# A change to a kernel

A Trainium2 kernel in raw Bass. Each change is traced through the code before it is run; then its result is given, and at the end why.

## The inputs

From the reference program:

~~~python
kernel_name = 'mk_macaron_d1_jaxref_r4_a49bb4'
_drawn_inputs = setup_inputs
def setup_inputs(seed: int=0):
    np.random.seed(seed)
    _w = jnp.asarray
    def _L0_attn_setup():
        import jax, jax.numpy as jnp
        import numpy as np
        B, T, D, H = (4, 512, 256, 16)
        HD = D // H
        EPS = 1e-05
        NEG = 10000000000.0
        key = jax.random.key(seed)
        k1, k2, k3 = jax.random.split(key, 3)
        return {'target': jax.random.normal(k1, (B, T, D), dtype=jnp.float32), 'w_qkv': jax.random.normal(k2, (D, 3 * D), dtype=jnp.float32) * 0.02, 'w_proj': jax.random.normal(k3, (D, D), dtype=jnp.float32) * (0.02 / np.sqrt(24.0)), 'b_proj': jnp.zeros((D,), dtype=jnp.float32), 'ln_gamma': jnp.ones((D,), dtype=jnp.float32), 'ln_beta': jnp.zeros((D,), dtype=jnp.float32)}
    _L0_attn_in = _L0_attn_setup()
    def _L0_ffn_setup():
        import jax, jax.numpy as jnp
        import numpy as np
        B, T, D_IN, D_OUT = (4, 512, 256, 256)
        N_EXPERTS, N_ACTIVE = (8, 2)
        key = jax.random.key(seed)
        k1, k2, k3, k4, k5 = jax.random.split(key, 5)
        s_in = 1.0 / np.sqrt(D_IN)
        x = jax.random.normal(k1, (B, T, D_IN), dtype=jnp.float32)
        w_router = jax.random.uniform(k2, (N_EXPERTS, D_IN), jnp.float32, -s_in, s_in)
        b_router = jax.random.uniform(k3, (N_EXPERTS,), jnp.float32, -s_in, s_in)
        w_experts = jax.random.uniform(k4, (N_EXPERTS, D_OUT, D_IN), jnp.float32, -s_in, s_in)
        b_experts = jax.random.uniform(k5, (N_EXPERTS, D_OUT), jnp.float32, -s_in, s_in)
        return {'x': x, 'w_router': w_router, 'b_router': b_router, 'w_experts': w_experts, 'b_experts': b_experts}
    _L0_ffn_in = _L0_ffn_setup()
    _d = {'L0_attn_target': _L0_attn_in['target'], 'L0_attn_w_qkv': _L0_attn_in['w_qkv'], 'L0_attn_w_proj': _L0_attn_in['w_proj'], 'L0_attn_b_proj': _L0_attn_in['b_proj'], 'L0_attn_ln_gamma': _L0_attn_in['ln_gamma'], 'L0_attn_ln_beta': _L0_attn_in['ln_beta'], 'L0_ffn_w_router': _L0_ffn_in['w_router'], 'L0_ffn_b_router': _L0_ffn_in['b_router'], 'L0_ffn_w_experts': _L0_ffn_in['w_experts'], 'L0_ffn_b_experts': _L0_ffn_in['b_experts']}
    _x0 = _d['L0_attn_target']
    _d['L0_attn_target'] = jax.random.normal(jax.random.fold_in(jax.random.key(seed), 1), (4, 1024, 256), dtype=_x0.dtype)
    del _x0
    return _d
def setup_inputs(seed=0):
    import zlib
    import numpy as np
    out = dict(_drawn_inputs(seed))
    spreads = {'L0_attn_b_proj': (0.0, 0.1),
     'L0_attn_ln_gamma': (1.0, 0.2),
     'L0_attn_ln_beta': (0.0, 0.1)}
    factors = {'L0_attn_w_qkv': 8.0, 'L0_attn_w_proj': 8.0}
    for name, (base, spread) in spreads.items():
        noise = np.random.default_rng([zlib.crc32(name.encode()), seed]).standard_normal(out[name].shape)
        drawn = base * np.exp(spread * noise) if base else spread * noise
        out[name] = jnp.asarray(drawn.astype(out[name].dtype))
    for name, factor in factors.items():
        out[name] = (out[name] * factor).astype(out[name].dtype)
    return out
~~~

## The kernel

This version passes the check below. Parts that the changes do not touch are left out, as marked.

~~~python
from contextlib import ExitStack
import concourse.bass as bass
import numpy as np
from concourse import mybir
F32 = mybir.dt.float32
F32R = mybir.dt.float32r
BF16 = mybir.dt.bfloat16
ALU = mybir.AluOpType
ACT = mybir.ActivationFunctionType
AX = mybir.AxisListType
ds = bass.ds
P = 128
BATCH, SEQ, D = 4, 1024, 256
TOK = BATCH * SEQ
# ... lines 15 to 17 left out
HEADS, HD = 16, 16
CH = 512
TPC = CH // P
NCH = TOK // CH
# ... lines 22 to 26 left out
SLOT = 32
SCALE = HD ** -0.5
MASKED = -1.0e30
ROWS = 6 * HD
# ... lines 31 to 41 left out
def at(events):
    return max(events, 0) + CREDIT if isinstance(events, int) else events + CREDIT
# ... lines 44 to 81 left out
        s.before = sb("before", [P, TPC * NE, NE])
# ... lines 83 to 115 left out
def ffn(nc, s, ctx, a, first):
# ... lines 117 to 128 left out
    if first:
# ... lines 130 to 135 left out
        q.consts, q.bias_zero, q.bias_step, q.bias_placed = once("consts"), once("bias_zero"), once("bias_step"), once("bias_placed")
# ... lines 137 to 144 left out
    q.ffn_bank, q.combined, q.x_ready = sem("ffn_bank"), sem("combined"), sem("x_ready")
    q.apart = sem("apart")
    if first:
        q.st2, q.aggr2, q.std2, q.rstd2, q.norm2 = sem("st2"), sem("aggr2"), sem("std2"), sem("rstd2"), sem("norm2")
        q.xh2_ready, q.turned2, q.hi2_ready, q.lo2_ready = sem("xh2_ready"), sem("turned2"), sem("hi2_ready"), sem("lo2_ready")
        q.v_bank, q.v_ready, q.qk_bank = sem("v_bank"), sem("v_ready"), sem("qk_bank")
        q.qk_hi, q.qk_rest, q.qk_mid, q.qk_lo = sem("qk_hi"), sem("qk_rest"), sem("qk_mid"), sem("qk_lo")
# ... lines 152 to 210 left out
    last_slot = NCH if first else NCH - 1
# ... lines 212 to 218 left out
    def takes_first(c, n):
        return first and isinstance(c, int) and c == NCH - 1 and n < FIRST[0] // TPC
    def exists(c):
        return not isinstance(c, int) or 0 <= c < NCH
# ... lines 223 to 264 left out
    def ring_wait(pe, c, i):
        if i >= 4:
            pe.wait_ge(q.combined, at(32 * c + 2 * (i - 3) if exists(c) else 32 * NCH))
# ... lines 268 to 273 left out
    def sync(sp):
        if first:
# ... lines 276 to 291 left out
            load_x(2, 2, NCH)
# ... lines 293 to 296 left out
        def load_attention(m, par):
# ... lines 298 to 301 left out
            for h in range(DK):
                rows = s.att_rec[h * KT:(h + 1) * KT, cols].unsqueeze(1).broadcast_to([KT, HD, CH])
                sp.dma_start(rec[par][:, h, :], rows).then_inc(loaded, 16)
        def store_parts(m):
            for j in range(4):
                dst = (s.q_parts, s.k_parts)[j // 2]
                sp.wait_ge(q.qk_lo, at(4 * m + j + 1))
                sp.dma_start(dst[:, (j % 2) * P:(j % 2 + 1) * P, ds(CH * m, CH)].rearrange("a p n -> p a n"),
                             part[j][:]).then_inc(q.stored[j], 16)
        def slot(c, par, nth):
            if first:
                if isinstance(c, int) and c == NCH:
                    sp.wait_ge(q.ffn_bank, at(16 * NCH))
                    a.load(sp, Group(0, 1))
                if isinstance(c, int) and c == NCH - 2:
                    for j in range(4):
                        sp.wait_ge(q.stored[j], at(16 * (SEQ // CH)))
                    a.load(sp, Group(0, 0))
                if exists(c - 1):
                    store_parts(c - 1)
            else:
                if exists(c + 3):
                    load_attention(c + 3, 1 - par)
                sp.wait_ge(q.x_ready, at(TPC * c + TPC))
                sp.dma_start(s.out[:, tiles(c), :], s.xs[:, tiles(c), :]).then_inc(q.written, 16)
        if not first:
            def lead(early, block):
                if (early, block) == (1, 0):
                    sp.wait_ge(a.v_copied, at(NG))
                    for u in range(3):
                        sp.wait_ge(a.stored[u], at(16 * GH * HGS))
                        sp.wait_ge(a.rec_stored[u], at(16 * GH * HGS))
                    load_attention(0, 0)
                    load_attention(1, 1)
                if (early, block) == (0, -1):
                    load_attention(2, 0)
            a.sync(sp, lead)
        slots(sp, slot)
        if first:
            sp.wait_ge(q.later_in, 16 * 4)
        else:
            sp.wait_ge(q.written, at(16 * NCH))
    def gpsimd(pool):
        if first:
            pool.memset(s.ident[:], 0.0).then_inc(q.consts, 1)
            pool.memset(s.before[:], 1.0).then_inc(q.consts, 1)
            pool.memset(s.eps[:], EPS).then_inc(q.consts, 1)
            pool.wait_ge(q.consts, 3)
            pool.affine_select(out=s.ident[:], in_=s.ident[:], compare_op=ALU.not_equal, fill=1.0, base=0,
                               pattern=[[-1, P]], channel_multiplier=1).then_inc(q.consts, 1)
            pool.memset(s.bias_rows[:], 0.0).then_inc(q.bias_zero, 1)
            before = s.before[:].rearrange("p (t e) f -> p t e f", e=NE)
            pool.affine_select(out=before, in_=before, compare_op=ALU.is_gt, fill=0.0, base=0,
                               pattern=[[0, TPC], [1, NE], [-1, NE]], channel_multiplier=0).then_inc(q.consts, 1)
        def clear_masks():
            for par in range(2):
                pool.memset(mask[par][:], 0.0).then_inc(q.mask_zero, 1)
        def add_tiles(c, which):
            for t in which:
                pool.wait_ge(q.combined, at(8 * (TPC * c + t) + 8))
                pool.sem_inc(q.apart, 1)
                pool.tensor_tensor(s.xs[:, row(c, t), :].rearrange("p a d -> p (a d)"), acc[t % 2][0][:],
                                   acc[t % 2][1][:], ALU.add).then_inc(q.x_ready, 1)
        def low_parts(m):
            for j in range(4):
                pool.wait_ge(q.qk_mid, at(4 * m + j + 1))
                pool.tensor_tensor(part[j][:, 2, :], rest[j % 2][:], part[j][:, 1, :],
                                   ALU.subtract).then_inc(q.qk_lo, 1)
        def add_bias(m):
            pool.wait_ge(q.resid_ready, at(m + 1))
            pool.wait_ge(q.xa_ready, at(2 * m))
            wide = s.bproj[:].unsqueeze(1).broadcast_to([P, TPC, D])
            pool.tensor_tensor(residb[:], resid[:], wide, ALU.add).then_inc(q.resid_bias, 1)
        def shift_x(m):
            pool.wait_ge(q.x2_ready, at(m))
            pool.sem_inc(q.apart, 1)
            pool.tensor_tensor(xb[:], s.xs[:, tiles(m), :], s.beta[:].unsqueeze(1).broadcast_to([P, TPC, D]),
                               ALU.add).then_inc(q.x_shifted, 1)
        def affine_add(m):
            pool.wait_ge(q.y_ready, at(m + 1))
            pool.tensor_tensor(yg[:], yn[:], s.gamma[:].unsqueeze(1).broadcast_to([P, TPC, D]),
                               ALU.mult).then_inc(q.scaled, 1)
            pool.wait_ge(q.scaled, at(m + 1))
            pool.wait_ge(q.x_shifted, at(m + 1))
            pool.sem_inc(q.apart, 1)
            pool.tensor_tensor(s.xs[:, tiles(m), :], yg[:], xb[:], ALU.add).then_inc(q.x2_ready, 1)
        def slot(c, par, nth):
# ... lines 389 to 394 stand in the diff
                    a.ready_group0(pool)
            else:
                if exists(c + 2):
                    affine_add(c + 2)
                add_tiles(c, (0, 1))
                if exists(c + 3):
                    add_bias(c + 3)
                    shift_x(c + 3)
                add_tiles(c, (2, 3))
        if first:
            clear_masks()
        else:
            def lead(early, block):
                if (early, block) == (0, 1):
                    clear_masks()
                if (early, block) == (1, 4):
                    pool.wait_ge(a.expd, at(a.nexp * (NG - 2)))
                    shift_x(0)
                    add_bias(0)
                if (early, block) == (0, 3):
                    add_bias(1)
                if (early, block) == (0, 4):
                    shift_x(1)
            a.gpsimd(pool, lead)
            add_bias(2)
            shift_x(2)
        slots(pool, slot)
        if first:
            pool.wait_ge(q.qk_bank, at(4 * NCH))
    def scalar(act):
        def weights_hi(banks):
            for k in banks:
                act.wait_ge(q.w_turned, k + 1)
                if k == 0:
                    src, dst = ring[0][:, 0:DK * NE], s.wr[0][:].rearrange("p k e -> p (k e)")
                else:
                    n, half = divmod(k - 1, DK)
                    src, dst = ring[k % 4][:], s.we[0][:, half, n * CH:(n + 1) * CH]
                act.activation(dst, src, ACT.Copy).then_inc(q.w_hi, 1)
        def split_hi(m, par):
            act.wait_ge(q.turned, at(m + 1))
            act.wait_ge(q.ffn_bank, at(16 * (m - 1)))
            for h in range(DK):
                act.activation(xt[par][0][:, h, :], pt[h][:], ACT.Copy).then_inc(q.hi_ready, 1)
        def logits_out(m):
            act.wait_ge(q.router_done, at(m + 1))
            act.wait_ge(q.logits_turned, at(m))
            act.activation(logits_t[:], pr[0:NE, :], ACT.Identity, bias=s.brouter[:, 0:1]).then_inc(q.logits_ready, 1)
        def mask_out(m, par):
            act.wait_ge(q.mask_turned, at(m + 1))
            act.wait_ge(q.bias_done, at(2 * (m - 1)))
            act.activation(mask_t[par][:], pr_b[:], ACT.Copy).then_inc(q.maskt_ready, 1)
        def bias_out(c, pair):
            act.wait_ge(q.bias_done, at(2 * c + pair + 1))
            act.wait_ge(q.combined, at(8 * (TPC * (c - 1) + 2 * pair + 2)))
            act.activation(ybias[pair][:].rearrange("p t d -> p (t d)"), pb[:], ACT.Copy).then_inc(q.bias_ready, 1)
        def spread(m):
            act.wait_ge(q.xh_ready, at(m))
            inverse_std(act, m, mv, std, ln, q.normed_aggr, q.std_done, q.rstd_done)
        def norm(m):
            act.wait_ge(q.norm_ready, at(m + 1))
            act.wait_ge(q.turned, at(m))
            act.sem_inc(q.apart, 1)
            normalize(act, xh, xs_tile(m), lambda t, n: ln[:, t, n:n + 1], q.xh_ready)
        def norm2(m):
            inverse_std(act, m, mv2, std2, s.ln2[:, tiles(m), :], q.aggr2, q.std2, q.rstd2)
            act.wait_ge(q.norm2, at(m + 1))
            act.wait_ge(q.turned2, at(m))
            act.sem_inc(q.apart, 1)
            normalize(act, xh2, xs_tile(m), ln2_of(m), q.xh2_ready)
        def split2(m):
            act.wait_ge(q.turned2, at(m + 1))
            act.wait_ge(q.v_bank, at(2 * m))
            act.wait_ge(q.qk_bank, at(4 * m))
            act.wait_ge(q.lo2_ready, at(m))
            for h in range(DK):
                last = act.activation(xt2r[0][:, h, :], pt[h][:], ACT.Copy)
            last.then_inc(q.hi2_ready, 1)
        def v_out(m):
            for pair in range(2):
                act.wait_ge(q.v_bank, at(2 * m + pair + 1))
# ... lines 476 to 497 left out
        def slot(c, par, nth):
# ... lines 499 to 526 left out
        if first:
# ... lines 528 to 533 left out
            act.wait_ge(q.consts, 3)
# ... lines 535 to 572 left out
        if first:
            for j in range(4):
                act.wait_ge(q.stored[j], at(16 * NCH))
    def tensor(pe):
        def turn(m):
# ... lines 578 to 580 left out
            elif isinstance(m, int):
                pe.wait_ge(q.xa_ready, at(2 * min(m + 2, NCH)))
# ... lines 583 to 608 left out
        def experts(c, par, t, which=range(4)):
            for n in which:
                ring_wait(pe, c, 4 * t + n)
                pair_product(ring[n][:], s.we, slice(n * CH, (n + 1) * CH), xt[par], slice(t * P, (t + 1) * P),
                             False).then_inc(q.ffn_bank, 1)
                if (t, n) == (TPC - 1, 2) and exists(c + 1):
                    turn_mask(c + 1, 1 - par)
                if takes_first(c, n):
                    if (t, n) == (0, 0):
                        pe.wait_ge(a.consts, at(2))
                        pe.wait_ge(q.maskt_ready, at(NCH))
                    a.first_scores(pe, FIRST[0] // TPC * t + n, FIRST[0] // TPC * t + n + 1)
        def turn2(m):
            pe.wait_ge(q.xh2_ready, at(m + 1))
            pe.wait_ge(q.lo_ready, at(2 * min(m + 3, NCH) if isinstance(m, int) else 2 * (m + 3)))
            pe.wait_ge(q.v_ready, at(2 * m))
            transpose_chunk(pt, xh2).then_inc(q.turned2, 1)
        def values(m):
            pe.wait_ge(q.lo2_ready, at(m + 1))
            for pair in range(2):
# ... lines 629 to 632 left out
                last.then_inc(q.v_bank, 1)
# ... lines 634 to 639 left out
        def project(m, par, pairs=(0, 1)):
            pe.wait_ge(q.att_ready, at(m + 1))
            pe.wait_ge(q.lo_ready, at(2 * (m - 1) if not isinstance(m, int) or m > 1 else 0))
# ... lines 643 to 650 left out
        def slot(c, par, nth):
            if not first and exists(c + 2):
                project(c + 2, par)
            if first and isinstance(c, int) and c == 0:
# ... lines 655 to 670 left out
            if first and not exists(c):
                pe.wait_ge(q.bias_ready, at(2 * NCH))
                pe.wait_ge(q.qk_rest, at(4 * (NCH - 1)))
# ... lines 674 to 707 left out
        if first:
            pe.wait_ge(q.consts, 4)
# ... lines 710 to 737 left out
        if first:
            pe.wait_ge(q.v_ready, at(2 * NCH))
            pe.wait_ge(q.qk_rest, at(4 * NCH))
    def vector(dve):
# ... lines 742 to 761 left out
        def norm(m):
            if first and isinstance(m, int) and m <= 2:
# ... lines 764 to 809 left out
        def combine(c, par, t):
            done = 8 * (TPC * c + t)
            for n in range(4):
                dve.wait_ge(q.ffn_bank, at(16 * c + 4 * t + n + 1))
# ... lines 814 to 829 left out
        def qk_rests(m):
            for j in range(4):
                dve.wait_ge(q.qk_hi, at(4 * m + j + 1))
                dve.wait_ge(q.qk_lo, at(4 * m + j - 1))
                dve.tensor_tensor(rest[j % 2][:], ring[j][:], part[j][:, 0, :], ALU.subtract).then_inc(q.qk_rest, 1)
        def attended(m, par, nth):
            dve.wait_ge((q.num_loaded0, q.num_loaded1)[par], at(16 * 3 * (nth + 1)))
# ... lines 837 to 849 left out
        def slot(c, par, nth):
# ... lines 851 to 863 left out
            if not first and exists(c + 3):
                attended(c + 3, 1 - par, nth + 1 + par)
# ... lines 866 to 880 left out
        if first:
# ... lines 882 to 884 left out
            dve.wait_ge(q.consts, 5)
            dve.sem_inc(q.apart, 1)
            dve.tensor_copy(s.ident_b[:], s.ident[:]).then_inc(q.consts, 1)
# ... lines 888 to 967 left out
def attention(nc, s, ctx):
# ... lines 969 to 971 left out
    nexp = sum(len(u) for u in eunits)
    nmax = len(munits) + 1
    early = 14
    nkb = len(keys)
    half_blocks = CH // P
    assert nmax % 3 == 0
    offset = s.behind_v
    def sb(name, shape, dt=F32):
        nonlocal offset
        here, size = offset, int(np.prod(shape[1:])) * (2 if dt == BF16 else 4)
        offset += -(-size // 32) * 32
        return nc.alloc_sbuf_tensor_at(f"b_{name}", shape, dt, offset=here)
    a = Signals()
    a.every = every = []
    def sem(name):
        every.append(ctx.enter_context(nc.semaphore(f"b_{name}")))
        return every[-1]
    assert (NG - 1) % 3 == 0
    qs, ks, vs = [None] * 3, [None] * 3, [None] * 2
    for u in (1, 2):
        qs[u], ks[u] = sb(f"qs{u}", [MROWS, GH, SEQ], BF16), sb(f"ks{u}", [MROWS, GH, SEQ], BF16)
    turned = sb("turned", [GH * KT, P])
    turned_rest = sb("turned_rest", [GH * KT, P])
    mparts = [sb(f"mparts{u}", [GH * KT, 3, P], BF16) for u in range(3)]
    probs = [sb("probs0", [P, GH, CH])]
    vs[1] = sb("vs1", [P, KT, GH, SLOT])
    probs += [sb(f"probs{n}", [P, GH, CH]) for n in range(1, 4)]
    oev = [sb(f"oev{u}", [P, SEQ]) for u in range(2)]
    den = [sb(f"den{u}", [P, SEQ // SLOT]) for u in range(3)]
    rcp = [sb(f"rcp{u}", [P, SEQ // SLOT]) for u in range(3)]
    vs[0] = sb("vs0", [P, KT, GH, SLOT])
    qs[0], ks[0] = sb("qs0", [MROWS, GH, SEQ], BF16), sb("ks0", [MROWS, GH, SEQ], BF16)
    neg1 = [sb(f"neg1{u}", [P, GH, KT]) for u in range(3)]
    neg2 = [sb(f"neg2{u}", [P, GH, KT - CH // P]) for u in range(3)]
    below = sb("below", [P, CH], BF16)
    masked_b = below[:, CH - P:CH]
    a.es = es = s.banks[0:3]
    a.ms = ms = s.banks[3:6]
    a.os = os_ = s.banks[6:8]
    consts, vones = sem("consts"), sem("vones")
    loaded = [sem(f"loaded{u}") for u in range(3)]
    mplaced = [sem(f"mplaced{u}") for u in range(3)]
    stored = [sem(f"stored{u}") for u in range(3)]
    den_placed = [sem(f"den_placed{u}") for u in range(3)]
    mscore, mread = sem("mscore"), sem("mread")
    mfinal, mpart = sem("mfinal"), sem("mpart")
    escore, expd, kept, summed = sem("escore"), sem("expd"), sem("kept"), sem("summed")
    apart = sem("apart")
    rec_stored = [sem(f"rec_stored{u}") for u in range(3)]
    v_copied, o_copied, inverted = sem("v_copied"), sem("o_copied"), sem("inverted")
    def slots(slot):
        for g in range(NG):
            slot(Group(0, 0) + g)
    def exists(g):
        return not isinstance(g.n, int) or 0 <= g.n < NG
    def lead_step(lead, g, block):
        if isinstance(g.n, int) and g.n >= NG - 2:
            lead(NG - 1 - g.n, block)
    def stream(g):
        rest = [(g + 1, n) for n in range(early, len(munits))] if exists(g + 1) else []
        new = [(g + 2, n) for n in range(early)] if exists(g + 2) else []
        turn = [(g + 1, None)] if exists(g + 1) else []
        return rest + new[:3] + turn + new[3:]
    first_stream = ([(Group(0, 0), n) for n in range(len(munits))] + [(Group(0, 1), n) for n in range(3)] + [(Group(0, 0), None)]
                    + [(Group(0, 1), n) for n in range(3, early)])
    def place(g, n):
        return nmax + early + nmax * g.n + n, (early + n) % 3
    def exp_bank(g, unit):
        return (nexp * g.u + unit) % 3
    unit0 = [sum(len(u) for u in eunits[:b]) for b in range(nkb + 1)]
    sel_blocks = [b for b, (j, half, start, width) in enumerate(keys) if half * CH + start == j * P]
    def load(sp, g):
        sp.wait_ge(escore, at(nexp * (g.n - 2)))
        head, tok = (g.n % HGS) * (GH * HD), (g.n // HGS) * SEQ
        for part, (piece, reps) in enumerate(PARTS):
            q_src = s.q_parts[part, ds(head, GH * HD), ds(tok, SEQ)].rearrange("(c r) n -> r c n", r=HD)
            for a in range(reps):
                sp.dma_start(qs[g.u][piece + a:ROWS:6, :, :], q_src).then_inc(loaded[g.u], 16)
                k_src = s.k_parts[a, ds(head, GH * HD), ds(tok, SEQ)].rearrange("(c r) n -> r c n", r=HD)
                sp.dma_start(ks[g.u][piece + a:ROWS:6, :, :], k_src).then_inc(loaded[g.u], 16)
# ... lines 1052 to 1070 stand in the diff
        pe.wait_ge(mread, at(position - 2))
        if n is None:
            pe.wait_ge(mfinal, at(g.n + 1))
            nc.tensor.transpose(ms[bank][0:GH * KT, 0:P], neg1[g.u][:].rearrange("p c i -> p (c i)"),
                                s.ident[:]).then_inc(mscore, 1)
            return
        if n == 0:
            pe.wait_ge(loaded[g.u], at(16 * 12 * (g.turn + 1)))
        i, lo, width, heads, diagonal = munits[n]
        for a, c in enumerate(heads):
            last = nc.tensor.matmul(ms[bank][:, a * width:(a + 1) * width], qs[g.u][0:ROWS, c, i * P:(i + 1) * P],
                                    ks[g.u][0:ROWS, c, lo:lo + width], start=True, stop=True)
        last.then_inc(mscore, 1)
    def max_read(dve, entry, position, bank):
        g, n = entry
        dve.wait_ge(mscore, at(position + 1))
        if n is None:
            t, r, m = turned, turned_rest, mparts[g.u]
            dve.tensor_copy(t[:], ms[bank][0:GH * KT, 0:P]).then_inc(mread, 1)
            dve.wait_ge(mread, at(position + 1))
            if not (isinstance(g.turn, int) and g.turn == 0):
                dve.wait_ge(mplaced[g.u], at(16 * 3 * g.turn))
            dve.tensor_copy(m[:, 0, :], t[:]).then_inc(mpart, 1)
            dve.wait_ge(mpart, at(5 * g.n + 1))
            dve.tensor_tensor(r[:], t[:], m[:, 0, :], ALU.subtract).then_inc(mpart, 1)
            dve.wait_ge(mpart, at(5 * g.n + 2))
            dve.tensor_copy(m[:, 1, :], r[:]).then_inc(mpart, 1)
            dve.wait_ge(mpart, at(5 * g.n + 3))
            dve.tensor_tensor(m[:, 2, :], r[:], m[:, 1, :], ALU.subtract).then_inc(mpart, 2)
            return
        i, lo, width, heads, diagonal = munits[n]
        dst = neg1[g.u][:, heads[0]:heads[0] + len(heads), i:i + 1] if lo == 0 else \
            neg2[g.u][:, heads[0]:heads[0] + len(heads), i - CH // P:i - CH // P + 1]
        if diagonal:
            for a in range(len(heads)):
                part = ms[bank][:, a * width:(a + 1) * width]
                last = dve.tensor_tensor_reduce(part, part, below[:, CH - width:CH], -1.0, 3.0e38, ALU.add, ALU.min,
                                                dst[:, a, :])
            last.then_inc(mread, 1)
        else:
            dve.tensor_reduce(dst, ms[bank][:, 0:len(heads) * width].rearrange("p (h w) -> p h w", w=width), AX.X,
                              ALU.max, negate=True).then_inc(mread, 1)
        if n == len(munits) - 1:
            dve.wait_ge(mread, at(position + 1))
            late = neg1[g.u][:, :, CH // P:KT]
            dve.tensor_tensor(late, late, neg2[g.u][:], ALU.min).then_inc(mfinal, 1)
    def first_bank(position):
        return 0 if position < FIRST[0] else position % 3
    def first_scores(pe, lo, hi):
        for position in range(lo, hi):
            if position < FIRST[0]:
                pe.wait_ge(mread, at(position))
            max_scores(pe, first_stream[position], position, first_bank(position))
    def first_reads(dve, lo, hi):
        for position in range(lo, hi):
            max_read(dve, first_stream[position], position, first_bank(position))
    def sync(sp, lead):
        def place_maxima(g):
            sp.wait_ge(mpart, at(5 * g.n + 5))
            for part in range(3):
                sp.dma_start(qs[g.u][ROWS + part:ROWS + part + 1, :, :].rearrange("a c n -> a (c n)"),
                             mparts[g.u][:, part, :]).then_inc(mplaced[g.u], 16)
        def store(g):
            head, tok = (g.n % HGS) * (GH * HD), (g.n // HGS) * SEQ
            sp.wait_ge(o_copied, at(2 * g.n + 2))
            for c in range(GH):
                sp.dma_start(s.att_num[ds(head + c * HD, HD), ds(tok, SEQ)],
                             oev[g.n % 2][SLOT * c:SLOT * c + HD, :]).then_inc(stored[g.u], 16)
                sp.dma_start(den[g.u][SLOT * c:SLOT * (c + 1), :],
                             oev[g.n % 2][SLOT * c + HD:SLOT * c + HD + 1, :]).then_inc(den_placed[g.u], 16)
        def store_inverse(g):
            tok = (g.n // HGS) * SEQ
            sp.wait_ge(inverted, at(g.n + 1))
            for c in range(GH):
                dst = s.att_rec[ds((g.n % HGS) * GH + c, 1), ds(tok, SEQ)].rearrange("a (p n) -> (a p) n", p=SLOT)
                sp.dma_start(dst, rcp[g.u][SLOT * c:SLOT * (c + 1), :]).then_inc(rec_stored[g.u], 16)
        place_maxima(Group(0, 0))
        for one in s.qk_stored:
            sp.wait_ge(one, at(16 * NCH))
        def slot(g):
            if exists(g + 2):
                load(sp, g + 2)
            lead_step(lead, g, -1)
            if exists(g + (-1)):
                store(g + (-1))
            lead_step(lead, g, 0)
            if exists(g + 1):
                place_maxima(g + 1)
            if exists(g + (-1)):
                store_inverse(g + (-1))
        slots(slot)
        store(Group(0, 0) + (NG - 1))
        store_inverse(Group(0, 0) + (NG - 1))
        for u in range(3):
# ... lines 1165 to 1172 stand in the diff
                    pool.wait_ge(expd, at(nexp * g.n + unit0[b + 1]))
                    pool.sem_inc(apart, 1)
                    part = probs[b % 4][:, :, 0:P]
                    pool.affine_select(out=part, in_=part, compare_op=ALU.is_ge, fill=0.0, base=0,
                                       pattern=[[0, GH], [1, P]], channel_multiplier=-1).then_inc(kept, 1)
                if b == 2 and exists(g + 1):
                    pool.wait_ge(summed, at(nkb * g.n))
                    copy_values(pool, g + 1)
                lead_step(lead, g, b)
        slots(slot)
    def scalar(act, lead):
        def copy_out(g, half):
            act.wait_ge(summed, at(nkb * g.n + (4 if half == 0 else nkb)))
            if exists(g + (-2)):
                old = g + (-2)
                act.wait_ge(stored[old.u], at(16 * GH * (old.turn + 1)))
                act.wait_ge(den_placed[old.u], at(16 * GH * (old.turn + 1)))
            act.activation(oev[g.n % 2][:, half * CH:(half + 1) * CH], os_[half][:], ACT.Copy).then_inc(o_copied, 1)
        def slot(g):
            for b, (j, half, start, width) in enumerate(keys):
                for n, heads in enumerate(eunits[b]):
                    unit = unit0[b] + n
                    act.wait_ge(escore, at(nexp * g.n + unit + 1))
                    if n == 0:
                        act.wait_ge(summed, at(nkb * g.n + b - 3))
                    hp = len(heads)
                    act.activation(probs[b % 4][:, heads[0]:heads[0] + hp, 0:width],
                                   es[exp_bank(g, unit)][:, 0:hp * width].rearrange("p (h w) -> p h w", w=width),
                                   ACT.Exp, scale=SCALE).then_inc(expd, 1)
                if b == 1 and exists(g + (-1)):
                    copy_out(g + (-1), 1)
                if b == 5:
                    copy_out(g, 0)
                lead_step(lead, g, b)
        slots(slot)
        copy_out(Group(0, 0) + (NG - 1), 1)
    def tensor(pe, lead):
        def exp_unit(g, b, n):
            j, half, start, width = keys[b]
            unit = unit0[b] + n
            if unit == 0:
                pe.wait_ge(mplaced[g.u], at(16 * 3 * (g.turn + 1)))
            pe.wait_ge(expd, at(nexp * g.n + unit - 2))
            for a, c in enumerate(eunits[b][n]):
                first_q = half * CH + start
                last = nc.tensor.matmul(es[exp_bank(g, unit)][:, a * width:(a + 1) * width],
                                        ks[g.u][:, c, j * P:(j + 1) * P], qs[g.u][:, c, first_q:first_q + width],
                                        start=True, stop=True)
            last.then_inc(escore, 1)
        def products(g, b):
            j, half, start, width = keys[b]
            pe.wait_ge(expd, at(nexp * g.n + unit0[b + 1]))
            if b in sel_blocks:
                pe.wait_ge(kept, at(len(sel_blocks) * g.n + sel_blocks.index(b) + 1))
            if b == 0:
                pe.wait_ge(v_copied, at(g.n + 1))
            if j == 0:
                pe.wait_ge(o_copied, at(2 * g.n - 1 + half))
            for c in range(GH):
                last = nc.tensor.matmul(os_[half][SLOT * c:SLOT * (c + 1), start:CH], vs[g.n % 2][:, j, c, :],
                                        probs[b % 4][:, c, 0:width], start=(j == 0),
                                        stop=(j == (half + 1) * CH // P - 1))
            last.then_inc(summed, 1)
        first_scores(pe, FIRST[-1], len(first_stream))
        pe.wait_ge(vones, at(5))
        def slot(g):
            lead_step(lead, g, -1)
            entries = list(enumerate(stream(g)))
            block = BEHIND
            for b in range(nkb):
                steps = paced(len(eunits[b]), MAXIMA[b], MAXIMUM_FIRST[b])
                here, count = PRODUCTS[b]
                unit = 0
                for n in range(len(steps) + 1):
                    if n == min(here, len(steps)):
                        for _ in range(count):
                            if block >= 0:
                                products(g, block)
                            elif exists(g + (-1)):
                                products(g + (-1), nkb + block)
                            block += 1
                    if n < len(steps) and not steps[n]:
                        exp_unit(g, b, unit)
                        unit += 1
                    elif n < len(steps) and entries:
                        at, entry = entries.pop(0)
                        max_scores(pe, entry, *place(g, at))
                lead_step(lead, g, b)
            assert not entries and block == nkb + BEHIND
        slots(slot)
        products(Group(0, 0) + (NG - 1), nkb - 2)
        products(Group(0, 0) + (NG - 1), nkb - 1)
    def vector(dve, lead):
        first_reads(dve, FIRST[-1], len(first_stream))
        def invert(g):
            dve.wait_ge(den_placed[g.u], at(16 * GH * (g.turn + 1)))
            dve.wait_ge(rec_stored[g.u], at(16 * GH * g.turn))
            dve.reciprocal(rcp[g.u][:], den[g.u][:]).then_inc(inverted, 1)
        def slot(g):
            for at, entry in enumerate(stream(g)):
                max_read(dve, entry, *place(g, at))
                lead_step(lead, g, at)
                if at == min(INVERT_AT, len(stream(g)) - 1) and exists(g + (-1)):
                    invert(g + (-1))
            if not stream(g):
                lead_step(lead, g, 0)
            if not stream(g) and exists(g + (-1)):
                invert(g + (-1))
        slots(slot)
        lead(0, 2)
        invert(Group(0, 0) + (NG - 1))
# ... lines 1284 to 1290 stand in the diff
          "L0_ffn_w_router", "L0_ffn_b_router", "L0_ffn_w_experts", "L0_ffn_b_experts")
def kernel(**inputs):
    import numpy as np
    import concourse.bacc as bacc
    from concourse.bass_utils import run_bass_kernel_spmd
    nc = bacc.Bacc("TRN2", target_bir_lowering=False, num_devices=1)
    arrays, args = {}, []
    for name in INPUTS:
        a = np.ascontiguousarray(inputs[name])
        arrays[name] = a
        args.append(nc.dram_tensor(name, a.shape, mybir.dt.from_np(a.dtype), kind="ExternalInput").ap())
    out = nc.dram_tensor("out", (BATCH, SEQ, D), F32, kind="ExternalOutput").ap()
    build(nc, *args, out)
    r = run_bass_kernel_spmd(nc, [arrays], core_ids=[0])
    return r.results[0]["out"]
~~~

## The check

Each version is built for the chip and then run in the instruction-level simulator with its race detector on. The run must end, and the outputs must be finite and agree with the reference within bounds. A version can fail by a data race, a semaphore race, a deadlock, NaN or inf, wrong values, a read of memory that it has not written, or a refusal by the build. The simulator fills memory that was never written with NaN and refuses most reads of bytes that still belong to an earlier tile. The race detector takes semaphore waits and drains, with what follows from them, as order. Queue order serves between TensorE's matmuls and transposes, except in the row-tile case below; on another engine it does not order a compute instruction's write after an earlier compute instruction's read, whatever the distance. It also counts as data races, when nothing orders them, two engines on one PSUM bank and 32-partition quadrant, reads included; two matmuls from different row tiles of one tiling mode into one bank and quadrant; and two Pool instructions in which different Q7 cores both read or both write the same 16 partitions, the cores being counted from each operand's start partition. A wait on an engine's compute instruction covers its earlier compute instructions. Most reads of SBUF or PSUM bytes last written under another tensor's name are refused, padding included.

## Change 1, to the kernel above

~~~diff
--- before.py
+++ after.py
@@ -389,6 +389,12 @@
             if first:
                 if exists(c):
                     add_tiles(c, range(TPC))
+                if isinstance(c, int) and c == NCH:
+                    pool.wait_ge(q.ffn_bank, at(16 * NCH))
+                    a.ones_keys(pool, 1)
+                    pool.wait_ge(q.v_bank, at(2 * NCH))
+                    a.ones_keys(pool, 2)
+                    a.ones_values(pool, 1)
                 if exists(c - 1):
                     low_parts(c - 1)
                 if isinstance(c, int) and c == NCH - 2:
@@ -1052,19 +1058,18 @@
     def copy_values(pool, g):
         src = s.v_all[:, ds((g.n // HGS) * KT, KT), ds((g.n % HGS) * (GH * HD), GH * HD)]
         pool.tensor_copy(vs[g.n % 2][:, :, :, 0:HD], src.rearrange("p j (c r) -> p j c r", r=HD)).then_inc(v_copied, 1)
-    def ones(pool, u):
-        if u < 2:
-            pool.memset(vs[u][:, :, :, HD:SLOT], 1.0).then_inc(vones, 1)
-            pool.wait_ge(vones, at(2 * u + 1))
+    def ones_values(pool, u):
+        pool.memset(vs[u][:, :, :, HD:SLOT], 1.0).then_inc(vones, 1)
+    def ones_keys(pool, u):
         pool.memset(ks[u][ROWS:MROWS, :, :], 1.0).then_inc(vones, 1)
-        pool.wait_ge(vones, at(min(2 * u + 2, 5)))
     def ready_group0(pool):
         pool.memset(below[:], 0.0).then_inc(consts, 1)
         pool.wait_ge(consts, at(1))
         pool.affine_select(out=masked_b[:], in_=masked_b[:], compare_op=ALU.is_ge, fill=MASKED, base=0,
                            pattern=[[-1, P]], channel_multiplier=1).then_inc(consts, 1)
         pool.wait_ge(consts, at(2))
-        ones(pool, 0)
+        ones_values(pool, 0)
+        ones_keys(pool, 0)
         copy_values(pool, Group(0, 0))
     def max_scores(pe, entry, position, bank):
         g, n = entry
@@ -1165,8 +1170,6 @@
             sp.wait_ge(stored[u], at(16 * GH * len(range(u, NG, 3))))
             sp.wait_ge(rec_stored[u], at(16 * GH * len(range(u, NG, 3))))
     def gpsimd(pool, lead):
-        for u in (1, 2):
-            ones(pool, u)
         def slot(g):
             for b, (j, half, start, width) in enumerate(keys):
                 if b in sel_blocks:
@@ -1284,7 +1287,7 @@
     a.nexp, a.v_copied, a.mread, a.expd, a.o_copied, a.stored, a.rec_stored = nexp, v_copied, mread, expd, o_copied, stored, rec_stored
     a.max_banks = place(Group(0, 0) + (NG - 2), len(stream(Group(0, 0) + (NG - 2))) - 1)[0] + 1
     a.v_read, a.load, a.ready_group0, a.first_scores, a.first_reads = v_copied, load, ready_group0, first_scores, first_reads
-    a.consts = consts
+    a.consts, a.ones_keys, a.ones_values = consts, ones_keys, ones_values
     a.sync, a.gpsimd, a.scalar, a.tensor, a.vector = sync, gpsimd, scalar, tensor, vector
     return a
 INPUTS = ("L0_attn_target", "L0_attn_w_qkv", "L0_attn_w_proj", "L0_attn_b_proj", "L0_attn_ln_gamma", "L0_attn_ln_beta",
~~~

### Trace

1. The diff, hunk by hunk.
- Hunk 1, `ffn` Pool `slot`, branch `first`, at `c == NCH` (8): adds waits on `q.ffn_bank` (128) and `q.v_bank` (16), and memsets of `ks[1]`, `ks[2]` (partitions `ROWS:MROWS`) and `vs[1][:, :, :, HD:SLOT]`, ahead of `low_parts(7)`. Each memset increments `vones`.
- Hunk 2: `ones` is split into `ones_values` and `ones_keys`; both `pool.wait_ge(vones, ...)` lines go. `ready_group0` calls both for `u = 0`, then `copy_values`.
- Hunk 3: the loop `for u in (1, 2): ones(pool, u)` leaves the attention `gpsimd`.
- Hunk 4: exports the two names on `a`.

2. Count of `vones`. `ready_group0` runs at `c == NCH - 2` (6) and gives 1 and 2. Slot 8 exists, since `last_slot = NCH if first`, and gives 3, 4, 5. The old count was 2 + 2 + 1 = 5. The one remaining wait is `pe.wait_ge(vones, at(5))`, which needs all five increments; no smaller set meets it. All increments come before it, so neither a semaphore race nor a short count arises.

3. Can the new waits block for ever? `ffn_bank` gains one per expert product, 4 tiles × 4 = 16 per chunk, 128 after chunk 7; `sp` already waits for `at(16 * NCH)`. `v_bank` gains 2 per chunk, 16 after `values(7)`. `values(7)` needs `lo2_ready` 8, which follows `split2(7)`, which waits `qk_bank` 28, `v_bank` 14, `turned2` 8. `turned2` 8 needs `xh2_ready` 8 and so `add_tiles(7)`, issued in Pool slot 7. The Pool work now held back is `low_parts(7)`, giving `qk_lo` 29 to 32. `qk_rests(7)` at `j = 2` waits `qk_lo` 29 on DVE, but that is behind `qk_hi` 31, after chunk 7's projections, whose operand `split2(7)` already provides. The TensorE order of `values(7)` and those projections is in lines left out. The printed lines show no cycle.

4. The waits that went with `ones`. The old sequence was memset `vs[u]`, wait `2u+1`, memset `ks[u]`, wait. So every memset finished before the next Pool instruction began. The Trainium skill, "GPSIMD Engine Reference", states that consecutive Pool instructions are no barrier between Q7 cores: each core moves on to the next instruction once its own share is done. The new neighbours need checking pair by pair.

5. Which cores touch which partitions? `ROWS = 6 * 16 = 96`. `MROWS` is not printed; `place_maxima` writes `qs` rows 96 to 98 and `exp_unit` uses all of `ks[g.u][:, c, ...]`, so the range starts at 96 and ends at 128 at most. The check counts cores from each operand's start partition. For `ks[u][96:MROWS]` core 0 writes partitions 96 to 111. For `vs[u][:, ...]`, starting at 0 over 128 partitions, core 6 writes partitions 96 to 111. The check's rule counts two Pool instructions in which different cores both write the same 16 partitions as a race; it speaks of partitions, not of bytes, so distinct tensors do not clear it.

6. `ready_group0`, slot 6. The lines now read:
`pool.wait_ge(consts, at(2))`, `ones_values(pool, 0)`, `ones_keys(pool, 0)`, `copy_values(pool, Group(0, 0))`.
The wait on `consts` orders the `affine_select` before all three. Is there a wait between the `vs[0]` memset and the `ks[0]` memset? `ones_values` is one line, `.then_inc(vones, 1)`, and `ones_keys` begins with its memset. `pool.wait_ge(vones, at(2 * u + 1))` stood there and is gone. Core 6 of the first and core 0 of the second both write partitions 96 to 111 with nothing ordering them. This is a data race by the check's rule, on every schedule, because no wait exists.

7. The next pair. `copy_values` writes `vs[0][:, :, :, 0:HD]` from partition 0, so core 6 writes 96 to 111 directly after the `ks[0]` memset did so with core 0. `pool.wait_ge(vones, at(min(2 * u + 2, 5)))` closed this before; it too is removed, and `copy_values` has no wait of its own. A second unordered pair. Against the `vs[0]` memset the copy uses the same cores and disjoint columns (0:16 and 16:32), which is clean.

8. Slot 8, hunk 1. `ones_keys(1)` and `ones_keys(2)` both start at 96 and use the same core. The preceding Pool instruction is `low_parts(6)` of slot 7, a 128-partition write; whether `ffn_bank` 128 transitively covers it depends on lines left out. `ones_keys(2)` is followed at once by `ones_values(1)`: core 0 and core 6 again on 96 to 111, no wait between. Then `low_parts(7)` writes `part[j][:, 2, :]` after `qk_mid` 29, a semaphore unrelated to `vones`; it follows from `qk_bank`, not from the memsets. Further pairs of the same kind.

9. Do the earlier memsets land on live bytes? The buffers are placed by hand from `s.behind_v`. `qs[1]`, `ks[1]` come first and `sp` loads group 1 into them after `ffn_bank` 128, the same wait Pool now takes; the load writes rows below 96, the memset rows from 96. `ks[2]` and `vs[1]` lie further on, guarded by `v_bank` 16. Which `ffn` tensors share those addresses is in lines left out; the old position came after `pool.wait_ge(q.qk_bank, at(4 * NCH))`, which the new one lacks. This stays open, and could only fail later than step 6.

10. Readers. `max_scores` reads `ks[g.u][0:ROWS]` only. `exp_unit` and `products`, which read the ones, come after `pe.wait_ge(vones, at(5))`, so every such byte is written under its own name first. The memsets are the same SBUF operands on Pool as before, with no PSUM operand and no new space.

11. Weighing. The counts hold, no deadlock shows, and values are unchanged. The first fault met is step 6, in slot 6 of the first `ffn`: the `vs[0]` and `ks[0]` memsets, unordered, different cores on partitions 96 to 111, certain on every schedule. Step 7 follows directly, step 8 later, and the aliasing of step 9 is only possible. The forecast is that the race detector reports a data race.

Verdict before the run: it fails with a data race (chance of passing: 7 in 100).

### Result

The version failed with a data race.

~~~text
RaceCondition: Serialization hazard (Pool instruction with Q7 core 6 writing SBUF partitions 96-111 then Pool instruction with Q7 core 0 writing SBUF partitions 96-111): the earlier instruction is Pool instruction #68 and engine Pool is only synchronized with Pool instructions through #67 when the current instruction issues; two Q7 cores both reading, or both writing, the same 16 SBUF partitions at the same time can corrupt data and hang the Pool engine (seen on trn2 hardware). Make the Pool engine wait for the earlier instruction's completion before it issues the current one.
Earlier instruction:
I-1264 :  PL Memset wait:S[b_consts]>=10 out=[dt.float32@b_vs0_71_set+16:[[1024, 128], [32, 32], [1, 16]]] mode=Const constant=1065353216  update:S[b_vones]++1
Current instruction:
I-1265 :  PL Memset out=[dt.bfloat16@b_ks0_73_set+393216:[[4096, 3], [1, 4096]]] mode=Const constant=16256  update:S[b_vones]++1
~~~

## Trying a fix

Step 6 found it: I-1264 is the `vs[0]` memset (core 6), I-1265 the `ks[0]` memset (core 0), both on partitions 96-111, with `vones` unawaited. Steps 7 and 8 name its siblings. Each core change needs a completion wait, including after `low_parts(6)`.

~~~diff
--- before.py
+++ after.py
@@ -392,7 +392,9 @@
                 if isinstance(c, int) and c == NCH:
                     pool.wait_ge(q.ffn_bank, at(16 * NCH))
+                    pool.wait_ge(q.qk_lo, at(4 * (NCH - 1)))
                     a.ones_keys(pool, 1)
                     pool.wait_ge(q.v_bank, at(2 * NCH))
                     a.ones_keys(pool, 2)
+                    pool.wait_ge(a.vones, at(4))
                     a.ones_values(pool, 1)
                 if exists(c - 1):
@@ -1070,5 +1072,7 @@
         pool.wait_ge(consts, at(2))
         ones_values(pool, 0)
+        pool.wait_ge(vones, at(1))
         ones_keys(pool, 0)
+        pool.wait_ge(vones, at(2))
         copy_values(pool, Group(0, 0))
     def max_scores(pe, entry, position, bank):
@@ -1288,5 +1292,5 @@
     a.max_banks = place(Group(0, 0) + (NG - 2), len(stream(Group(0, 0) + (NG - 2))) - 1)[0] + 1
     a.v_read, a.load, a.ready_group0, a.first_scores, a.first_reads = v_copied, load, ready_group0, first_scores, first_reads
-    a.consts, a.ones_keys, a.ones_values = consts, ones_keys, ones_values
+    a.consts, a.ones_keys, a.ones_values, a.vones = consts, ones_keys, ones_values, vones
     a.sync, a.gpsimd, a.scalar, a.tensor, a.vector = sync, gpsimd, scalar, tensor, vector
     return a
~~~

Waits for `vones` 1 and 2 separate the slot 6 writes; `qk_lo` 28 covers `low_parts(6)` and `vones` 4 covers both later key memsets. Every awaited increment comes from an earlier Pool instruction, so these waits add no cycle, and the total stays five. The remaining risk is step 9: `ks[2]` or `vs[1]` may share bytes with a tensor still in use after `v_bank` 16. That rests on lines left out, but the hand-placed guards look deliberate, so passing is likely. Chance of passing: 77 in 100.

The patched version passed the check.

The run confirms that the patched version passes the simulator's check; it was not run on a chip. The `vones` waits cure the fault and keep the early memsets, giving up the overlap of neighbouring Pool writes by different cores. No run tested one wait alone. Whether `q.qk_lo` at 28 is needed, or only adds order, rests on left-out lines, as did the forecast's reading of the `ks[2]` and `vs[1]` guards.

## Why change 1 failed

The check's rule decides the case: two Pool instructions with nothing that orders them race when different Q7 cores both read or both write the same 16 partitions, with the cores counted from each operand's start partition; here both write. Before the change, `pool.wait_ge(vones, at(2 * u + 1))` stood between the two memsets and `pool.wait_ge(vones, at(min(2 * u + 2, 5)))` stood after them. The message says such overlap can corrupt data and hang Pool, seen on trn2 hardware.

The trace in hindsight. Step 6 decided it, on the rule and core count of step 5, and named the reported pair.

Step 5 had to bound `MROWS`; the three rows in the message settle it at 99. The further pairs of steps 7 and 8 were not reported, as the earlier pair failed first; the patched version orders them with waits on `vones`. Step 8's doubt about `low_parts(6)` is made moot by the added `q.qk_lo` wait, not answered, since no run shows whether other waits already covered it. Steps 3 and 9 rested partly on left-out lines; the patched version keeps the `ffn_bank` and `v_bank` waits and passes, so neither deadlock nor aliasing showed in the simulator.

To carry over. When a change splits or moves Pool memsets and drops the waits behind them, compare the start partitions of each Pool instruction's operands with those of every earlier Pool instruction that no wait covers yet, not only its neighbour. Where different Q7 cores both read or both write the same 16 partitions, the later instruction must be ordered after the completion of the earlier one, even for different tensors.
